# A change to a kernel

A Trainium2 kernel in raw Bass. Each change is traced through the code before it is run; then its result is given, and at the end why.

## The inputs

From the reference program:

~~~python
kernel_name = 'mk_vit_tower_d2_tok_img768_r4_accd10'
~~~

The reference program's inputs, by name, type and shape:

~~~text
x: float32 [4, 3, 224, 224]
L0_tok_conv_w: float32 [192, 3, 4, 4]
L0_tok_conv_b: float32 [192]
L0_tok_k_w: float32 [96, 192]
L0_tok_k_b: float32 [96]
L0_tok_v_w: float32 [96, 192]
L0_tok_v_b: float32 [96]
L0_tok_q_w: float32 [96, 192]
L0_tok_q_b: float32 [96]
L0_tok_proj_w: float32 [192, 96]
L0_tok_proj_b: float32 [192]
L0_attn_Wq: float32 [192, 64]
L0_attn_Wk: float32 [192, 64]
L0_attn_Wv: float32 [192, 192]
L0_attn_Wf: float32 [192, 64]
L0_attn_bf: float32 [64]
L0_attn_Wo: float32 [192, 192]
L0_attn_gamma: float32 [192]
L0_attn_beta: float32 [192]
L0_ffn_w1: float32 [192, 96]
L0_ffn_b1: float32 [96]
L0_ffn_w2: float32 [96, 8]
L0_ffn_b2: float32 [8]
L0_ffn_down_w: float32 [8, 192, 256]
L0_ffn_down_b: float32 [8, 256]
L0_ffn_up_w: float32 [8, 256, 192]
L0_ffn_gamma: float32 [192]
L0_ffn_beta: float32 [192]
L1_attn_w_qkv: float32 [576, 192]
L1_attn_w_proj: float32 [192, 192]
L1_attn_b_proj: float32 [192]
L1_ffn_w_in: float32 [1024, 192]
L1_ffn_g_in: float32 [192]
L1_ffn_w_out: float32 [192, 512]
L1_ffn_g_out: float32 [512]
~~~

## The kernel

This version passes the check below. Parts that the changes do not touch are left out, as marked.

~~~python
from contextlib import ExitStack
import concourse.bass as bass
from concourse import mybir
F32 = mybir.dt.float32
F32R = mybir.dt.float32r
BF16 = mybir.dt.bfloat16
U32 = mybir.dt.uint32
I32 = mybir.dt.int32
ACT = mybir.ActivationFunctionType
ALU = mybir.AluOpType
AX = mybir.AxisListType
B = 4
TOK = 3136
D = 192
KC = 96
T = 112
# ... lines 17 to 55 left out
def mixer_phase(nc, ins, h, bns, eye, held):
    with ExitStack() as ctx:
        sb, ps, sem = allocator(nc, ctx, held)
        conv = sb("conv", [KC, 2, X1])
        wqkv = sb("wqkv", [KC, 3, 2, 96])
# ... lines 61 to 95 left out
        w_in = sem("w_in")
# ... lines 97 to 134 left out
        def _(sp):
            sp.dma_start(conv[:], ins["conv"]).then_inc(w_in, 16)
            sp.dma_start(wqkv[:], ins["wqkv"]).then_inc(w_in, 16)
            sp.dma_start(bqkv[:], ins["bqkv"]).then_inc(w_in, 16)
            sp.dma_start(projT[:], ins["projT"]).then_inc(w_in, 16)
            sp.dma_start(projb[:], ins["projb"]).then_inc(w_in, 16)
            sp.dma_start(e48[:], ins["e48"]).then_inc(w_in, 16)
            sp.dma_start(eye[:], ins["eye"]).then_inc(w_in, 16)
# ... lines 143 to 239 left out
        def _(pe):
            pe.wait_ge(w_in, 16 * 7)
# ... lines 242 to 389 left out
        def _(dve):
            dve.wait_ge(w_in, 16 * 7)
# ... lines 392 to 536 left out
def attend_route_phase(nc, ins, h, bns, mean, rstd, minus, eye, held, gate, slot, shift, tile_e, tile_r, down,
# ... lines 538 to 542 left out
    with ExitStack() as ctx:
# ... lines 544 to 548 left out
        wo = sb("wo", [KC, 2, D])
        betb = sb("betb", [KC, 2, T])
        brow = sb("brow2", [T, D])
        gam = sb("gam", [KC, 2])
        bet = sb("bet", [KC, 2])
        sgn = sb("sgn", [128, 1])
        mask = sb("mask", [T, T])
        ones = sb("ones_scan", [128, CH])
# ... lines 557 to 578 left out
        nT = sb("nT2", [KC, 2, CH])
        w1 = sb("w1_3", [KC, 2, KC])
        b1 = sb("b1_3", [KC, 1])
        w2 = sb("w2_3", [KC + 1, E])
        earlier = sb("before3", [T, T], F32R)
        all_rows = sb("ones3", [T, T], F32R)
        number = sb("number3", [T, E])
        before = sb("before_in3", [T, T])
# ... lines 587 to 592 left out
        xrT = sb("xrT3", [KC, 2, CH])
        r1 = sb("r1", [KC + 1, CH])
# ... lines 595 to 598 left out
        both = sb("both3", [T, TPC, 1])
# ... lines 600 to 619 left out
        pqk = ps("pqk2", [128, 512])
        pff = ps("pff2", [128, 512])
        pvo = ps("pvo2", [T, 2, 512])
        pat = ps("pat2", [T, 512])
        pst = ps("pst2", [128, 512])
        prt = pat[0:KC, 0:CH]
        plg = pat[:, CH:CH + TPC * E]
        prk = pat[:, 0:(TPC + 1) * E]
        names = ("w_in", "w_ready", "brow_mm", "minus_out", "xn_ready", "xtr_mm", "xn_half", "xH_out", "xL_out", "wx_in", "wx_high", "wx_low", "qk_mm", "ff_mm", "v_mm",
# ... lines 629 to 631 left out
        S = {n: sem(f"{n}_2") for n in names}
        route_names = ("w_in", "w_ready", "down_in", "high", "split", "cleared", "ranks_ready", "stat_out", "agg_out", "veps_out", "rstd_out", "off_out",
# ... lines 634 to 642 left out
        def _(sp):
            sp.dma_start(wx[:], ins["wx"]).then_inc(S["wx_in"], 16)
            for dst, name in ((bff, "bff"), (gam, "gam2"),
                              (bet, "bet2"), (sgn, "sgn"), (mask, "mask")):
                sp.dma_start(dst[:], ins[name]).then_inc(S["w_in"], 16)
            sp.dma_start(wo[:], ins["wo2"]).then_inc(S["w_in"], 16)
            for dst, name in ((w1[:], "w1"), (b1[:], "b1"), (w2[:], "w2"), (before[:], "before"),
                              (number[:], "number"), (region[:], "region"), (steps[:], "steps")):
                sp.dma_start(dst, ins[name]).then_inc(R["w_in"], 16)
            for half in range(2):
                sp.dma_start(down[:, :, 2 + half, :].bitcast(F32), ins["down"][:, half]).then_inc(down_in[half], 16)
            sp.wait_ge(R["w_ready"], 2)
# ... lines 655 to 663 left out
            sp.wait_ge(R["filled"], 16 * (2 * E - 1))
        @block.gpsimd
        def _(pool):
            for n, (buf, value) in enumerate(((ones[:], 1.0), (eps5[:], 1e-5), (mhalf[:], -0.5),
                                              (vt[:, :, D:V1], 1.0), (qt[M:128], 0.0), (kt[M:128], 0.0),
                                              (ktok[:, :, M:128], 0.0))):
                nc.gpsimd.memset(buf, value).then_inc(S["w_ready"], 1)
                pool.wait_ge(S["w_ready"], n + 1)
            for n, (buf, value) in enumerate(((r1[KC:KC + 1], 1.0), (zero[:], 0.0))):
                nc.gpsimd.memset(buf, value).then_inc(R["w_ready"], 1)
                pool.wait_ge(R["w_ready"], n + 1)
            def factor(g):
                if g:
                    pool.wait_ge(S["rst_out"], g)
                pool.wait_ge(S["agg_out"], g + 1)
                nc.gpsimd.tensor_tensor(veps[:], agg[:, :, 1], eps5[:], ALU.add).then_inc(S["poolc"], 1)
                pool.wait_ge(S["poolc"], g + 1)
                nc.gpsimd.tensor_tensor(rst[:], veps[:], mhalf[:], ALU.pow).then_inc(S["rst_out"], 1)
            def factor_route(r):
                if r:
                    pool.wait_ge(R["rstd_out"], r)
                pool.wait_ge(R["agg_out"], r + 1)
                nc.gpsimd.tensor_tensor(veps3[:], agg3[:, :, 1], eps5[:], ALU.add).then_inc(R["veps_out"], 1)
                pool.wait_ge(R["veps_out"], r + 1)
                nc.gpsimd.tensor_tensor(rstd[:, r * TPC:(r + 1) * TPC], veps3[:], mhalf[:], ALU.pow).then_inc(
                    R["rstd_out"], 1)
            def scatter(r, tiles):
                if 0 in tiles:
                    pool.wait_ge(R["idx_out"], r + 1)
                for q in tiles:
                    for k in range(2):
                        nc.gpsimd.indirect_dma_start(
                            rows_in, bass.IndirectOffsetOnAxis(ap=idx[r % G3][:, 2 * q + k:2 * q + k + 1], axis=0),
                            xr[r % G3][:, q, :], None).then_inc(scattered[r % G3], 16)
            for g in range(NC + 4):
                if here(g - 4):
                    scatter(g - 4, (0, 1))
                if here(g - 1):
                    factor(g - 1)
                if here(g - 4):
                    scatter(g - 4, (2, 3))
                if here(g - 1):
                    factor_route(g - 1)
                if g == NC + 2:
                    pool.wait_ge(R["high"], 2)
                    nc.gpsimd.memset(down[64:128, :, 3, :].bitcast(F32), 0.0).then_inc(R["cleared"], 1)
                    pool.wait_ge(R["cleared"], 1)
            pool.wait_ge(R["split"], 2)
            for i in range(G3):
# ... lines 713 to 728 stand in the diff
                    pe.wait_ge(R["rT_out"], g - 2)
                for q in range(TPC):
                    for c in range(2):
                        mm = pe.transpose(ptr[:, c, q * T:(q + 1) * T], xn[g % 2][:, q, c * 128:(c + 1) * 128],
                                          eye[0:T, 0:T])
                mm.then_inc(S["xtr_mm"], 1)
            def project(g):
                pe.wait_ge(S["xL_out"], g + 1)
                if g == 0:
                    pe.wait_ge(S["wx_low"], 1)
                for dst, cols, done in ((pff, slice(128, 256), "ff_mm"), (pqk, slice(0, 128), "qk_mm")):
                    steps_ = ((wxh[:, 0, cols], xh[:, 0, :]), (wxh[:, 0, cols], xl[:]), (wxl[:, 0, cols], xh[:, 0, :]),
                              (wxh[:, 1, cols], xh[:, 1, :]), (wxl[:, 1, cols], xh[:, 1, :]))
                    for n, (w, x) in enumerate(steps_):
                        mm = pe.matmul(dst[:, 0:CH], w, x, start=(n == 0), stop=(n == 4))
                    mm.then_inc(S[done], 1)
            def values(g):
                if g:
                    pe.wait_ge(S["hh_out"], g)
                wh, wl = wxh[:, :, 256:256 + D], wxl[:, :, 256:256 + D]
                for q in range(TPC):
                    ts = slice(q * T, (q + 1) * T)
                    steps_ = ((xh[:, 0, ts], wh[:, 0]), (xh[:, 0, ts], wl[:, 0]), (xl[:, ts], wh[:, 0]),
                              (xh[:, 1, ts], wh[:, 1]), (xh[:, 1, ts], wl[:, 1]))
                    for n, (x, w) in enumerate(steps_):
                        mm = pe.matmul(pvo[:, q // 2, (q % 2) * VS:(q % 2) * VS + D], x, w,
                                       start=(n == 0), stop=(n == 4), skip_group_check=True)
                    if q % 2 == 1:
                        mm.then_inc(S["v_mm"], 1)
            def weights(g):
                pe.wait_ge(S["qk_out"], g + 1)
                for q in range(TPC):
                    mm = pe.matmul(pat[:, q * T:(q + 1) * T], kt[:, q * T:(q + 1) * T], qt[:, q * T:(q + 1) * T],
                                   start=True, stop=True)
                mm.then_inc(S["at_mm"], 1)
                for q in range(TPC):
                    mm = pe.transpose(pff[0:T, q * 128:(q + 1) * 128], kt[:, q * T:(q + 1) * T], eye[:])
                mm.then_inc(S["ktr_mm"], 1)
            def attend(g, tiles):
                reset = g % CPI == 0
# ... lines 769 to 774 stand in the diff
                elif g:
                    pe.wait_ge(S["h_out"], g)
                for q in tiles:
                    if g or q:
                        pe.wait_ge(S["snap_out"], g * TPC + q)
                    num = pvo[:, q // 2, (q % 2) * VS:(q % 2) * VS + V1]
                    pe.matmul(pst[:, 0:V1], ktok[:, q, :], vt[:, q, :], start=(reset and q == 0), stop=True,
                              skip_group_check=True).then_inc(S["st_mm"], 1)
                    mm = pe.matmul(num, at[:, q, :], vt[:, q, :], start=True, stop=(reset and q == 0),
                                   skip_group_check=True)
                    if not (reset and q == 0):
                        mm = pe.matmul(num, qt[:, q * T:(q + 1) * T], snap[:, q, :], start=False, stop=True,
                                       skip_group_check=True)
                if TPC - 1 in tiles:
                    mm.then_inc(S["num_mm"], 1)
            def transpose_n(g):
                pe.wait_ge(S["hh_out"], g + 1)
                for q in range(TPC):
                    for c in range(2):
                        mm = pe.transpose(ptr[0:KC, c, q * T:(q + 1) * T], hh[:, q, c * KC:(c + 1) * KC], eye[0:T, 0:T])
                mm.then_inc(S["ntr_mm"], 1)
            def wo_out(g, tiles):
                pe.wait_ge(S["nT_out"], g + 1)
                for q in tiles:
                    if q % 2 == 0 and g + 1 < NC:
                        pe.wait_ge(S["v_out"], 2 * g + 3 + q // 2)
                    for c in range(2):
                        mm = pe.matmul(pvo[:, q // 2, (q % 2) * VS:(q % 2) * VS + D], nT[:, c, q * T:(q + 1) * T],
                                       wo[:, c, :], start=(c == 0), stop=(c == 1), skip_group_check=True)
                    if q % 2 == 1:
                        mm.then_inc(S["wo_mm"], 1)
            def transpose_r(r):
                pe.wait_ge(R["xr_ready"], r + 1)
                pe.wait_ge(S["nT_out"], min(r + 2, NC))
                if r:
                    pe.wait_ge(R["rT_out"], r)
                for q in range(TPC):
                    for c in range(2):
                        mm = pe.transpose(ptr[0:KC, c, q * T:(q + 1) * T], xr[r % G3][:, q, c * KC:(c + 1) * KC],
                                          eye[0:T, 0:T])
                mm.then_inc(R["rtr_mm"], 1)
            def router(r):
                pe.wait_ge(R["rT_out"], r + 1)
                if r:
                    pe.wait_ge(R["rank_out"], r)
                for c in range(2):
                    mm = pe.matmul(prt, w1[:, c, :], xrT[:, c, :], start=(c == 0), stop=(c == 1))
                mm.then_inc(R["r1_mm"], 1)
            def logits(r):
                pe.wait_ge(R["r1_out"], r + 1)
                for q in range(TPC):
                    mm = pe.matmul(plg[:, q * E:(q + 1) * E], r1[:, q * T:(q + 1) * T], w2[:], start=True, stop=True,
                                   skip_group_check=True)
                mm.then_inc(R["lg_mm"], 1)
            def rank(r):
                pe.wait_ge(R["sel_out"], r + 1)
                if here(r + 3):
                    pe.wait_ge(S["at_out"], r + 4)
                out = prk.rearrange("p (q e) -> p q e", e=E)
                one = all_rows[:]
                pe.matmul(out[:, 0:1, :], earlier[:], sel[:, 0:1, :], start=True, stop=True, skip_group_check=True)
                pe.matmul(out[:, 1:TPC + 1, :], one, sel[:, 0:1, :].broadcast_to([T, TPC, E]), start=True, stop=False,
                          skip_group_check=True)
                pe.matmul(out[:, 1:TPC, :], earlier[:], sel[:, 1:TPC, :], start=False, stop=False, skip_group_check=True)
                for q in range(1, TPC):
                    mm = pe.matmul(out[:, q + 1:TPC + 1, :], one,
                                   sel[:, q:q + 1, :].broadcast_to([T, TPC - q, E]), start=False, stop=(q == TPC - 1),
                                   skip_group_check=True)
                mm.then_inc(R["rank_mm"], 1)
# ... lines 844 to 854 stand in the diff
                    rank(g - 3)
                if here(g - 2):
                    transpose_r(g - 2)
                if here(g) and here(g - 1):
                    wo_out(g - 1, (2, 3))
                if here(g):
                    attend(g, (0, 1))
                if here(g + 1):
                    transpose_x(g + 1)
                if here(g - 1) and here(g - 3):
                    rank(g - 3)
                if here(g):
                    attend(g, (2, 3))
                if here(g - 2):
                    router(g - 2)
                if here(g + 1):
                    project(g + 1)
                if here(g):
                    transpose_n(g)
                if here(g - 2):
                    logits(g - 2)
                if here(g + 1):
                    values(g + 1)
                if here(g):
                    wo_out(g, (0, 1))
        @block.scalar
        def _(act):
            nc.scalar.preload_act_table_set("natural_log_exp_and_others")
            act.wait_ge(S["minus_out"], 1)
            def normalise(g, tiles):
                if 0 in tiles and g >= 2:
                    act.wait_ge(S["xtr_mm"], g - 1)
                for q in tiles:
                    t = g * TPC + q
                    ac = nc.scalar.activation(xn[g % 2][:, q, 0:D], h[:, t, :], ACT.Identity, bias=minus[:, t:t + 1],
                                              scale=rstd[:, t:t + 1])
                if TPC - 1 in tiles:
                    ac.then_inc(S["xn_half"], 1)
                    act.wait_ge(S["xn_half"], g + 1)
                    nc.scalar.copy(xn[g % 2][:, :, D:256], xn[g % 2][:, :, 128:D]).then_inc(S["xn_ready"], 1)
            def normalise_route(r, tiles):
                if 0 in tiles:
                    act.wait_ge(R["off_out"], r + 1)
                    if r >= G3:
                        act.wait_ge(scattered[r % G3], 16 * 2 * TPC * (r // G3))
                x = xr[r % G3]
                for q in tiles:
                    t = r * TPC + q
                    ac = nc.scalar.activation(x[:, q, 0:D], h[:, t, :], ACT.Identity, bias=minus[:, t:t + 1],
                                              scale=rstd[:, t:t + 1])
                if TPC - 1 in tiles:
                    ac.then_inc(R["half_out"], 1)
                    act.wait_ge(R["half_out"], r + 1)
                    nc.scalar.copy(x[:, :, D:256], x[:, :, 128:D]).then_inc(R["xr_ready"], 1)
            def take_r(r):
                act.wait_ge(R["rtr_mm"], r + 1)
                nc.scalar.copy(xrT[:, :, :], ptr[0:KC, :, 0:CH]).then_inc(R["rT_out"], 1)
            def take_hidden(r):
                nc.scalar.preload_act_table(ACT.Gelu)
                act.wait_ge(R["r1_mm"], r + 1)
                nc.scalar.activation(r1[0:KC], prt, ACT.Gelu, bias=b1[:]).then_inc(R["r1_out"], 1)
                nc.scalar.preload_act_table_set("natural_log_exp_and_others")
            def take_ex(r):
                act.wait_ge(R["lg_out"], r + 1)
                nc.scalar.activation(ex[:], lg[:], ACT.Exp).then_inc(R["ex_out"], 1)
            def take_n(g):
                act.wait_ge(S["ntr_mm"], g + 1)
                nc.scalar.copy(nT[:, :, :], ptr[0:KC, :, 0:CH]).then_inc(S["nT_out"], 1)
            def gate(g):
                act.wait_ge(S["gate_in"], g + 1)
                nc.scalar.activation(gates[:], gates[:], ACT.Exp, scale=-1.0).then_inc(S["gate_out"], 1)
                act.wait_ge(S["gate_out"], 2 * g + 1)
                nc.scalar.activation(gates[:], gates[:], ACT.Ln, bias=1.0).then_inc(S["gate_out"], 1)
                act.wait_ge(S["elu_in"], g + 1)
                nc.scalar.activation(elu[:], elu[:], ACT.Exp).then_inc(S["elu_out"], 1)
            def values_out(g, i):
                act.wait_ge(S["v_mm"], 2 * g + i + 1)
                nc.scalar.copy(vt[:, 2 * i:2 * i + 2, 0:D],
                               pvo[:, i, 0:2 * VS].rearrange("p (q v) -> p q v", q=2)[:, :, 0:D]).then_inc(
                                   S["v_out"], 1)
            def decay(g):
                act.wait_ge(S["cum_out"], g + 1)
                nc.scalar.activation(dec[:], cum[:], ACT.Exp, scale=sgn[:]).then_inc(S["dec_out"], 1)
            def keys_out(g):
                act.wait_ge(S["ktr_mm"], g + 1)
                nc.scalar.copy(ktok[:, :, 0:M],
                               pff[0:T, 0:TPC * 128].rearrange("p (q m) -> p q m", q=TPC)[:, :, 0:M]).then_inc(
                    S["ktok_out"], 1)
            def high_x(g):
                act.wait_ge(S["xtr_mm"], g + 1)
                nc.scalar.copy(xh[:, :, :], ptr[:, :, 0:CH]).then_inc(S["xH_out"], 1)
            def states(g, tiles):
                for q in tiles:
                    act.wait_ge(S["st_mm"], g * TPC + q + 1)
                    nc.scalar.copy(snap[:, (q + 1) % TPC, :], pst[:, 0:V1]).then_inc(S["snap_out"], 1)
            def high(half):
                act.wait_ge(down_in[half], 16)
                nc.scalar.copy(down[:, :, half, :], down[:, :, 2 + half, :].bitcast(F32)).then_inc(R["high"], 1)
# ... lines 953 to 960 stand in the diff
            for i in range(2):
                values_out(0, i)
            for g in range(NC + 3):
                if here(g):
                    keys_out(g)
                if here(g + 2):
                    normalise(g + 2, (0,))
                if here(g - 2):
                    take_r(g - 2)
                if g == NC:
                    high(0)
                    high(1)
                if here(g + 2):
                    normalise(g + 2, (1,))
                if here(g):
                    states(g, (0,))
                if here(g + 2):
                    normalise(g + 2, (2,))
                if here(g):
                    states(g, (1,))
                if here(g + 2):
                    normalise(g + 2, (3,))
                if here(g + 1):
                    high_x(g + 1)
                if here(g):
                    states(g, (2, 3))
                if here(g - 2):
                    take_hidden(g - 2)
                if here(g + 1):
                    gate(g + 1)
                if here(g):
                    take_n(g)
                if here(g + 1):
                    values_out(g + 1, 0)
                    decay(g + 1)
                if here(g - 2):
                    take_ex(g - 2)
                if here(g - 1):
                    normalise_route(g - 1, (0, 1))
                if here(g + 1):
                    values_out(g + 1, 1)
                if here(g - 1):
                    normalise_route(g - 1, (2, 3))
        @block.vector
# ... lines 1005 to 1025 stand in the diff
                nc.vector.tensor_tensor(xh[64:128, 1, :], ptr[64:128, 1, 0:CH], xh[64:128, 1, :].bitcast(F32),
                                        ALU.subtract).then_inc(S["xL_out"], 1)
            def sums_out(g):
                dve.wait_ge(S["num_mm"], g + 1)
                two = [pvo[:, i, 0:2 * VS].rearrange("p (q v) -> p q v", q=2) for i in range(2)]
                for i in range(2):
                    ts = nc.vector.tensor_scalar(den[:, 2 * i:2 * i + 2, :], two[i][:, :, D:V1], 1e-6, None, ALU.add)
                ts.then_inc(S["hhc"], 1)
                dve.wait_ge(S["hhc"], 3 * g + 1)
                nc.vector.reciprocal(den[:], den[:]).then_inc(S["hhc"], 1)
                dve.wait_ge(S["hhc"], 3 * g + 2)
                for q in range(TPC):
                    ts = nc.vector.tensor_scalar(hh[:, q, :], two[q // 2][:, q % 2, 0:D], den[:, q, :], None, ALU.mult)
                ts.then_inc(S["hh_out"], 1)
            def sums_stats(g, tiles):
                dve.wait_ge(S["hh_out"], g + 1)
                for q in tiles:
                    bs = nc.vector.bn_stats(bn[:, q, :], hh[:, q, :])
                if TPC - 1 in tiles:
                    bs.then_inc(S["hhc"], 1)
            def sums_aggr(g):
                dve.wait_ge(S["hhc"], 3 * g + 3)
                for q in range(TPC):
                    ag = nc.vector.bn_aggr(agg[:, q, :], bn[:, q, :])
                ag.then_inc(S["agg_out"], 1)
            def gate_in(g):
                dve.wait_ge(S["ff_mm"], g + 1)
                nc.vector.tensor_scalar(gates[:], pff[:, 0:CH], bff[:], ZMIN, ALU.add, ALU.max).then_inc(S["gate_in"], 1)
            def elu_in(g):
                dve.wait_ge(S["qk_mm"], g + 1)
                nc.vector.tensor_scalar(elu[:], pqk[:, 0:CH], 0.0, None, ALU.min).then_inc(S["elu_in"], 1)
            def scan(g):
                dve.wait_ge(S["gate_out"], 2 * g + 2)
                nc.vector.tensor_tensor_scan(cum[:], ones[:], gates[:], 0.0 if g % CPI == 0 else tail[:],
                                             ALU.mult, ALU.subtract).then_inc(S["dvec"], 1)
                dve.wait_ge(S["dvec"], 3 * g + 1)
                nc.vector.tensor_copy(tail[:], cum[:, CH - 1:CH]).then_inc(S["dvec"], 1)
                dve.wait_ge(S["dvec"], 3 * g + 2)
                nc.vector.tensor_scalar(cum[:], cum[:], -20.0, 20.0, ALU.max, ALU.min).then_inc(S["cum_out"], 1)
            def elu_out(g):
                dve.wait_ge(S["elu_out"], g + 1)
                nc.vector.scalar_tensor_tensor(elu[:], pqk[:, 0:CH], 0.0, elu[:], ALU.max, ALU.add).then_inc(S["dvec"], 1)
            def q_and_k(g):
                dve.wait_ge(S["dvec"], 3 * g + 3)
                dve.wait_ge(S["dec_out"], g + 1)
                nc.vector.scalar_tensor_tensor(qt[0:M, :], elu[0:M, :], M ** -0.5, dec[0:M, :], ALU.mult, ALU.mult)
                nc.vector.tensor_tensor(kt[0:M, :], elu[M:128, :], dec[M:128, :], ALU.mult).then_inc(S["qk_out"], 1)
            def mask_weights(g):
                dve.wait_ge(S["at_mm"], g + 1)
                nc.vector.tensor_tensor(at[:, :, :], pat[:, 0:CH].rearrange("p (q t) -> p q t", q=TPC),
# ... lines 1076 to 1084 left out
            def add_bias(g):
                dve.wait_ge(S["h_out"], g + 1)
                hs = h[:, g * TPC:(g + 1) * TPC, :]
                nc.vector.tensor_tensor(hs, hs, brow[:].unsqueeze(1).broadcast_to([T, TPC, D]),
# ... lines 1089 to 1098 left out
            def offset(r):
                dve.wait_ge(R["rstd_out"], r + 1)
                ts = slice(r * TPC, (r + 1) * TPC)
                nc.vector.scalar_tensor_tensor(minus[:, ts], agg3[:, :, 0], -1.0, rstd[:, ts], ALU.mult,
# ... lines 1103 to 1126 left out
                link(nc.vector.tensor_tensor(pick[:], number[:].unsqueeze(1).unsqueeze(1).broadcast_to([T, TPC, 2, E]),
                                             which[:, :, 0:2].unsqueeze(3).broadcast_to([T, TPC, 2, E]), ALU.is_equal))
                nc.vector.tensor_tensor(sel[:], pick[:, :, 0, :], pick[:, :, 1, :], ALU.add).then_inc(R["sel_out"], 1)
            def share(r):
                link(nc.vector.scalar_tensor_tensor(both[:], total[:], 1e-8, both[:], ALU.mult, ALU.add))
                link(nc.vector.reciprocal(both[:], both[:]))
                link(nc.vector.tensor_tensor(gate[:, r * TPC:(r + 1) * TPC, :], top[:, :, 0:2],
                                             both[:].broadcast_to([T, TPC, 2]), ALU.mult))
            def take_rank(r):
                dve.wait_ge(R["rank_mm"], r + 1)
                nc.vector.tensor_tensor(pos[:], prk[:, 0:TPC * E].rearrange("p (q e) -> p q e", e=E),
                                        run[:].unsqueeze(1).broadcast_to([T, TPC, E]), ALU.add).then_inc(R["pos_out"], 1)
                dve.wait_ge(R["pos_out"], r + 1)
                nc.vector.tensor_tensor(run[:], prk[:, TPC * E:(TPC + 1) * E], run[:], ALU.add).then_inc(R["rank_out"], 1)
            def places(r):
                link(nc.vector.tensor_tensor(spot[:], pick[:], pos[:].unsqueeze(2).broadcast_to([T, TPC, 2, E]), ALU.mult))
                link(nc.vector.tensor_reduce(row[:], spot[:].rearrange("p q k e -> p (q k) e"), AX.X, ALU.add))
                nc.vector.tensor_copy(idx[r % G3][:], row[:]).then_inc(R["idx_out"], 1)
                link(nc.vector.tensor_copy(slot[:, r * 2 * TPC:(r + 1) * 2 * TPC], row[:]))
            def split_low(half):
                rows = slice(0, 64 if half == 1 else 128)
                dve.wait_ge(R["high"], half + 1)
                lo = down[rows, :, 2 + half, :]
                nc.vector.tensor_tensor(lo, lo.bitcast(F32), down[rows, :, half, :].bitcast(F32),
                                        ALU.subtract).then_inc(R["split"], 1)
            def map_tiles():
                nc.vector.tensor_copy(fill[:], run[0:1]).then_inc(R["map_out"], 1)
                nc.vector.tensor_tensor(count[:], run[:], region[:], ALU.subtract)
                K = TOK * B // CH
                link(nc.vector.tensor_scalar(bound[:], steps[:, 0:K], float(CH), None, ALU.mult))
                link(nc.vector.tensor_tensor(more[:], count[:].unsqueeze(2).broadcast_to([T, E, K]),
                                             bound[:].unsqueeze(1).broadcast_to([T, E, K]), ALU.is_gt))
                link(nc.vector.tensor_reduce(need[:], more[:], AX.X, ALU.add))
                link(nc.vector.tensor_tensor_scan(cumul[:], ones[0:T, 0:E], need[:], 0.0, ALU.mult, ALU.add))
                link(nc.vector.tensor_tensor(past, cumul[0:1].unsqueeze(1).broadcast_to([1, 64, E]),
                                             steps[0:1].unsqueeze(2).broadcast_to([1, 64, E]), ALU.is_le))
                link(nc.vector.tensor_tensor(gone, past, need[0:1].unsqueeze(1).broadcast_to([1, 64, E]), ALU.mult))
                link(nc.vector.tensor_reduce(which_e[:], past, AX.X, ALU.add))
                link(nc.vector.tensor_reduce(gone_t[:], gone, AX.X, ALU.add))
                nc.vector.tensor_scalar(tile_e[:], which_e[:], float(E - 1), None, ALU.min).then_inc(R["map_out"], 1)
                link(nc.vector.tensor_tensor(gone_t[:], steps[0:1], gone_t[:], ALU.subtract))
                link(nc.vector.tensor_scalar(which_e[:], which_e[:], float(REGION), None, ALU.mult))
                nc.vector.scalar_tensor_tensor(tile_r[:], gone_t[:], float(CH), which_e[:], ALU.mult,
                                               ALU.add).then_inc(R["map_out"], 1)
                nc.vector.tensor_scalar(shift[:, 1:E], need[:, 0:E - 1], float(CH), float(REGION), ALU.mult,
                                        ALU.subtract)
            dve.wait_ge(S["wx_high"], 1)
            nc.vector.tensor_tensor(wxl[:, 0], wx[:, 0], wxh[:, 0].bitcast(F32), ALU.subtract)
            nc.vector.tensor_tensor(wxl[64:128, 1], wxh[64:128, 1].bitcast(F32), wxh[64:128, 1].bitcast(F32), ALU.subtract)
# ... lines 1176 to 1186 stand in the diff
            nc.vector.tensor_copy(all_rows[:], ones[0:T, 0:T]).then_inc(R["ranks_ready"], 1)
# ... lines 1188 to 1193 stand in the diff
                    add_out(g - 1, 0)
                if here(g - 3):
                    choose(g - 3)
                if here(g - 1):
                    add_out(g - 1, 1)
                    add_bias(g - 1)
                    take_stats(g - 1)
                if here(g - 3):
                    take_rank(g - 3)
                if here(g + 1):
                    low_x(g + 1)
                if here(g):
                    sums_out(g)
                if here(g - 1):
                    offset(g - 1)
                if here(g - 3):
                    places(g - 3)
                if g == NC + 2:
                    map_tiles()
                if here(g + 1):
                    gate_in(g + 1)
                    elu_in(g + 1)
                if here(g):
                    sums_stats(g, (0, 1))
                if here(g + 1):
                    scan(g + 1)
                    elu_out(g + 1)
                if g >= NC and g - NC < 2:
                    split_low(g - NC)
                if here(g - 2):
                    softmax_head(g - 2)
                if here(g + 1):
                    q_and_k(g + 1)
                if here(g):
                    sums_stats(g, (2, 3))
                    sums_aggr(g)
                if here(g - 3):
                    share(g - 3)
def expert_phases(nc, ins, h, bns, mean, rstd, minus, eye, held, scattered):
    with ExitStack() as ctx:
        sb, ps, sem = allocator(nc, ctx)
        rows_in = nc.dram_tensor("rows_in", [ROWS, 256], F32, kind="Internal").ap()
        rows_out = nc.dram_tensor("rows_out", [NTILE * CH, D], F32, kind="Internal").ap()
        gate = sb("gate3", [T, NT, 2])
        slot = sb("slot3", [T, NT * 2])
        place = sb("place3", [T, NT * 2], U32)
        shift = sb("shift3", [T, E])
        with ExitStack() as inner:
            sbi, _, _ = allocator(nc, inner)
# ... lines 1243 to 1251 left out
def tile_phase(nc, ins, eye, down, slot, place, shift, tile_e, tile_r, rows_in, rows_out, held):
    with ExitStack() as ctx:
# ... lines 1254 to 1269 left out
        py = [ps(f"py3_{i}", [T, 2, 512]) for i in range(2)]
        names = ("w_in", "xtr_mm", "xT_out", "xL_out", "down_mm", "z_out", "zl_out", "up_mm", "y_out", "dvec", "high", "split")
        S = {n: sem(f"{n}_3b") for n in names}
# ... lines 1273 to 1277 left out
        def tiles(eng, tile):
# ... lines 1279 to 1288 left out
        def _(sp):
            sp.dma_start(downb[:], ins["downb"]).then_inc(S["w_in"], 16)
# ... lines 1291 to 1293 left out
            def load(t, i):
                src = rows(rows_in, t)
                if after(t, 2):
                    sp.wait_ge(S["w_in"], 16)
                    sp.wait_ge(S["xtr_mm"], t - 1)
                sp.dma_start(xb[i][:].rearrange("p q d -> p (q d)"), src).then_inc(x_in[i], 16)
            def load_down(t, i):
                e = sp.value_load(tile_e[0:1, bass.ds(t, 1)], min_val=0, max_val=E - 1)
                src = down[:].bitcast(F32)[:, bass.ds(e, 1)].rearrange("p e w d -> p (e w d)")
                if after(t, 2):
                    sp.wait_ge(S["w_in"], 16)
# ... lines 1305 to 1319 left out
            tiles(sp, tile)
# ... lines 1321 to 1323 left out
        def _(pe):
# ... lines 1325 to 1369 left out
            tiles(pe, tile)
            up(NTILE - 1, (NTILE - 1) % 2)
        @block.scalar
        def _(act):
            nc.scalar.preload_act_table(ACT.Gelu)
            act.wait_ge(S["w_in"], 16)
# ... lines 1376 to 1380 left out
            def gelu(t, i):
                e = act.value_load(tile_e[0:1, bass.ds(t, 1)], min_val=0, max_val=E - 1)
                for m in range(2):
                    bias = downb[:, bass.ds(2 * e + m, 1)]
                    act.wait_ge(S["w_in"], 16)
# ... lines 1386 to 1390 left out
            def store(t, i):
                act.wait_ge(S["w_in"], 16)
# ... lines 1393 to 1408 left out
            tiles(act, tile)
# ... lines 1410 to 1412 left out
        def _(pool):
# ... lines 1414 to 1420 left out
            tiles(pool, tile)
        @block.vector
        def _(dve):
# ... lines 1424 to 1464 left out
            tiles(dve, tile)
            take_y(NTILE - 1, (NTILE - 1) % 2, (NTILE - 1) // 2)
def linear_attention_phase(nc, ins, h, bns, rstd, minus, eye, gate, place, rows_out):
# ... lines 1468 to 1472 left out
    with ExitStack() as ctx:
        sb, ps, sem = allocator(nc, ctx)
        gam = sb("gam3", [T, D])
        bet = sb("bet3", [T, D])
# ... lines 1477 to 1514 left out
        pqk = [ps(f"pqk4_{i}", [128, 512]) for i in range(2)]
        pg = [ps(f"pg4_{i}", [128, 512]) for i in range(2)]
        po = ps("po4", [T, 2, 512])
        names = ("e_in", "w_in", "w_ready", "xa_out", "half_out", "acc_out", "stat_out", "agg_out", "veps_out",
# ... lines 1519 to 1522 left out
        S = {n: sem(f"{n}_4") for n in names}
# ... lines 1524 to 1530 left out
        def _(sp):
            sp.dma_start(gam[:], ins["gam3"]).then_inc(S["e_in"], 16)
            sp.dma_start(bet[:], ins["bet3"]).then_inc(S["e_in"], 16)
            for dst, name in ((wT[:], "wT4"), (wq[:], "wq4"), (wpT[:], "wpT4"), (heads[:], "heads"),
                              (wimg[RB:RB + 1, 1, :], "bproj4")):
                sp.dma_start(dst, ins[name]).then_inc(S["w_in"], 16)
        @block.gpsimd
        def _(pool):
            for n, (buf, value) in enumerate(((eps5[:], 1e-5), (mhalf[:], -0.5), (xTB[RB:RB + 1], 1.0),
                                              (wl[64:128, 1, :].bitcast(F32), 0.0))):
                nc.gpsimd.memset(buf, value).then_inc(S["w_ready"], 1)
                pool.wait_ge(S["w_ready"], n + 1)
            def gather_rows(g, tiles):
                if 0 in tiles and g >= 2:
                    pool.wait_ge(S["acc_out"], g - 1)
                for q in tiles:
# ... lines 1547 to 1575 left out
        def _(pe):
            pe.wait_ge(S["w_in"], 16 * NW)
            pe.wait_ge(S["w_ready"], 4)
# ... lines 1579 to 1597 left out
            def q_and_k(g, b, c):
                for m in range(3):
# ... lines 1600 to 1612 left out
                    for n, (w, x) in enumerate(steps):
                        mm = pe.matmul(pqk[m % 2][:, 0:CH], w, x, start=(n == 0), stop=(n == 4))
                    mm.then_inc(S["qk_mm"], 1)
            def map_out(n):
                if n % CPI == 0:
                    pe.wait_ge(S["wi_out"], n // CPI + 1)
                for r in range(2):
                    pe.wait_ge(S["h_out"], 2 * n + r + 1)
                    for i in range(2):
                        ts = slice((2 * r + i) * T, (2 * r + i + 1) * T)
                        dst = po[:, r, i * D:(i + 1) * D]
                        pe.matmul(dst, xTA[:, n % RING, ts], wimg[:, 0, :], start=True, stop=False,
                                  skip_group_check=True)
                        mm = pe.matmul(dst, xTB[:, n % RING, ts], wimg[0:RB + 1, 1, :], start=False, stop=True,
                                       skip_group_check=True)
                    mm.then_inc(S["o_mm"], 1)
            def turn_gram(b):
                pe.wait_ge(S["g_out"], b + 1)
                pe.wait_ge(S["b_sum"], CPI * (b + 1))
                pe.transpose(pqk[1][:, 0:128], gsb[:, 0, D - 128:D], eye[:]).then_inc(S["gt_mm"], 1)
            def two(i, cols):
                return pqk[1][0:ROWS4[i], i * D:i * D + cols]
# ... lines 1635 to 1694 left out
        def _(act):
# ... lines 1696 to 1729 left out
            def magnitudes(g, c, m):
# ... lines 1731 to 1733 left out
                nc.scalar.activation(junk[:], pqk[0][:, 0:CH], ACT.Abs,
# ... lines 1735 to 1757 left out
        def _(dve):
# ... lines 1759 to 1782 left out
            def add_moe(g):
                hs = h[:, g * TPC:(g + 1) * TPC, :]
                dve.wait_ge(S["nrm_out"], g + 1)
                nc.vector.tensor_tensor(yf[:], yf[:], gam[:].unsqueeze(1).broadcast_to([T, TPC, D]),
                                        ALU.mult).then_inc(S["dvec3"], 1)
                nc.vector.tensor_tensor(hs, hs, bet[:].unsqueeze(1).broadcast_to([T, TPC, D]),
# ... lines 1789 to 1822 left out
            def two(i, cols):
                return pqk[1][0:ROWS4[i], i * D:i * D + cols]
# ... lines 1825 to 1829 left out
            def gram_turned(b):
                dve.wait_ge(S["gt_mm"], b + 1)
                nc.vector.tensor_copy(gsb[0:RB, 1, 0:128], pqk[1][128 - RB:128, 0:128]).then_inc(S["gt_out"], 1)
# ... lines 1833 to 1850 left out
            def map_projected(b):
                dve.wait_ge(S["m1_mm"], b + 1)
                for i, r in enumerate(ROWS4):
                    ts = nc.vector.tensor_scalar(m1[0:r, i, :], two(i, D), scale[0:r, i:i + 1], None, ALU.mult)
                ts.then_inc(S["m1_out"], 1)
# ... lines 1856 to 1872 left out
            dve.wait_ge(S["w_in"], 16 * NW)
            split_weights()
            dve.wait_ge(S["e_in"], 32)
            for s in range(-3, NC):
# ... lines 1877 to 1899 left out
                if s >= 0:
                    dve.wait_ge(S["qk_mm"], 3 * s + 2)
                    nc.vector.tensor_reduce(sums[b % 2][:, 1, c:c + 1], pqk[1][:, 0:CH], AX.X, ALU.add,
# ... lines 1903 to 1914 left out
def bit_ffn_phase(nc, ins, h, bns, mean, rstd, var, eye, out):
    HID = 512
    MAGIC = 12582912.0
    with ExitStack() as ctx:
        sb, ps, sem = allocator(nc, ctx)
        win = sb("win5", [KC, 2, 2 * HID])
        wout = sb("wout5", [128, 4, D])
        winq = sb("winq5", [KC, 2, 2 * HID], BF16)
# ... lines 1923 to 1925 left out
        ones = sb("ones5", [128, 128])
# ... lines 1927 to 1937 left out
        xT = sb("xT5", [KC, 2, CH], BF16)
# ... lines 1939 to 1955 left out
        pxt = ps("pxt5", [KC, 2, CH], BF16)
# ... lines 1957 to 1960 left out
        names = ("w_in", "w_ready", "wc", "wsum_mm", "xq_out", "xtr_mm", "xT_out", "in_mm", "up_mm", "sg_out", "y_out", "yg_out",
                 "ssq_out", "r2_in", "r2_out", "gin_in", "yq_out", "ytr_mm", "yT_out", "o_mm", "o_out", "stored", "dvec",
                 "dvec2", "xg_out", "am_out", "fac_in", "fac_out", "poolc", "d2_out", "xr_out", "yr_out", "s2_out", "ya_out")
        S = {n: sem(f"{n}_5") for n in names}
# ... lines 1965 to 1968 left out
        def _(sp):
            sp.dma_start(gin[:], ins["gin5"]).then_inc(S["gin_in"], 16)
            for dst, name in ((win[:], "win5"), (wout[:], "wout5"), (gout[:], "gout5")):
                sp.dma_start(dst, ins[name]).then_inc(S["w_in"], 16)
# ... lines 1973 to 1979 left out
        def _(pool):
            nc.gpsimd.memset(ones[:], 1.0).then_inc(S["w_ready"], 1)
            pool.wait_ge(S["w_ready"], 1)
            nc.gpsimd.memset(mhalf[:], -0.5).then_inc(S["w_ready"], 1)
            pool.wait_ge(S["w_ready"], 2)
            pool.wait_ge(S["w_in"], 16 * NW)
# ... lines 1986 to 1999 left out
        def _(pe):
            pe.wait_ge(S["w_ready"], 2)
            pe.wait_ge(S["wc"], 1)
            pe.matmul(pup[0][:, 0:1], ones[:], wsum[:, 1:2], start=True, stop=True)
            pe.matmul(pga[0][:, 0:1], ones[:], wsum[:, 0:1], start=True, stop=True).then_inc(
                S["wsum_mm"], 1)
            pe.wait_ge(S["w_ready"], 2 + 3)
            def transpose_in(g):
# ... lines 2008 to 2010 left out
                for q in range(TPC):
                    for c in range(2):
                        mm = pe.transpose(pxt[:, c, q * T:(q + 1) * T], xq[:, q, c * KC:(c + 1) * KC], eyeb[0:T, 0:T])
# ... lines 2014 to 2062 left out
        def _(act):
# ... lines 2064 to 2066 left out
            act.wait_ge(S["w_ready"], 2 + 3)
# ... lines 2068 to 2120 left out
        def _(dve):
# ... lines 2122 to 2135 left out
            dve.wait_ge(S["w_ready"], 2)
# ... lines 2137 to 2142 left out
            nc.vector.tensor_tensor(fac[:], fac[:], rstd[:], ALU.mult).then_inc(S["w_ready"], 1)
# ... lines 2144 to 2146 left out
            dve.wait_ge(S["w_in"], 16 * NW)
            link(nc.vector.memset(wsum[:], 0.0))
            link(nc.vector.tensor_reduce(wsum[0:KC, 0:1], win[:], AX.XY, ALU.add, apply_absolute_value=True))
# ... lines 2150 to 2155 left out
            link(nc.vector.tensor_scalar(win[:], win[:], wsc[0:KC, 2:3], MAGIC, ALU.mult, ALU.add))
            link(nc.vector.tensor_scalar(win[:], win[:], MAGIC, 1.0, ALU.subtract, ALU.min))
            nc.vector.tensor_scalar(winq[:], win[:], -1.0, None, ALU.max).then_inc(S["w_ready"], 1)
            link(nc.vector.tensor_scalar(wout[:], wout[:], wsc[:, 3:4], MAGIC, ALU.mult, ALU.add))
            link(nc.vector.tensor_scalar(wout[:], wout[:], MAGIC, 1.0, ALU.subtract, ALU.min))
            nc.vector.tensor_scalar(woutq[:], wout[:], -1.0, None, ALU.max).then_inc(S["w_ready"], 1)
            dve.wait_ge(S["w_ready"], 5)
# ... lines 2163 to 2271 left out
def kernel(**inputs):
# ... lines 2273 to 2278 left out
    x1 = np.ones((B, X1, TOK), np.float32)
# ... lines 2280 to 2289 left out
    lay["conv"] = conv.reshape(2, KC, X1).transpose(1, 0, 2)
    w = np.stack([f["L0_tok_q_w"].T, f["L0_tok_k_w"].T, f["L0_tok_v_w"].T])
    lay["wqkv"] = w.reshape(3, 2, KC, 96).transpose(2, 0, 1, 3)
# ... lines 2293 to 2308 left out
    lay["gam2"] = f["L0_attn_gamma"].reshape(2, KC).T
    lay["bet2"] = f["L0_attn_beta"].reshape(2, KC).T
    lay["sgn"] = np.repeat(np.float32([1.0, -1.0]), 64)[:, None]
    lay["mask"] = np.triu(np.ones((T, T), np.float32))
# ... lines 2313 to 2325 left out
    lay["before"] = np.triu(np.ones((T, T), np.float32), 1)
# ... lines 2327 to 2332 left out
    lay["heads"] = np.kron(np.eye(8, dtype=np.float32), np.ones((16, 16), np.float32))
# ... lines 2334 to 2348 left out
~~~

## The check

Each version is built for the chip and then run in the instruction-level simulator with its race detector on. The run must end, and the outputs must be finite and agree with the reference within bounds. A version can fail by a data race, a semaphore race, a deadlock, NaN or inf, wrong values, a read of memory that it has not written, or a refusal by the build. The simulator fills memory that was never written with NaN and refuses most reads of bytes that still belong to an earlier tile.

## Change 1, to the kernel above

~~~diff
--- before.py
+++ after.py
@@ -713,16 +713,17 @@
                 pool.wait_ge(scattered[i], 16 * 2 * TPC * len(range(i, NC, G3)))
         @block.tensor
         def _(pe):
-            pe.wait_ge(S["w_in"], 16 * 6)
-            pe.wait_ge(S["w_ready"], 8)
-            for c in range(2):
-                mm = pe.matmul(pat[:, 0:D], betb[:, c, :], wo[:, c, :], start=(c == 0), stop=(c == 1))
-            mm.then_inc(S["brow_mm"], 1)
-            pe.wait_ge(S["w_ready"], 9)
-            for c in range(2):
-                mm = pe.matmul(pqk[0:KC, 0:D], ones[0:KC, 0:KC], wo[:, c, :], start=(c == 0), stop=(c == 1))
-            mm.then_inc(S["brow_mm"], 1)
-            pe.wait_ge(S["w_ready"], 10)
+            def bias_row():
+                pe.wait_ge(S["w_in"], 16 * 6)
+                pe.wait_ge(S["w_ready"], 8)
+                for c in range(2):
+                    mm = pe.matmul(pst[0:T, 0:D], betb[:, c, :], wo[:, c, :], start=(c == 0), stop=(c == 1))
+                mm.then_inc(S["brow_mm"], 1)
+            def column_sums():
+                pe.wait_ge(S["w_ready"], 9)
+                for c in range(2):
+                    mm = pe.matmul(pst[0:KC, 256:256 + D], ones[0:KC, 0:KC], wo[:, c, :], start=(c == 0), stop=(c == 1))
+                mm.then_inc(S["brow_mm"], 1)
             def transpose_x(g):
                 pe.wait_ge(S["xn_ready"], g + 1)
                 if here(g - 3):
@@ -769,6 +770,8 @@
                 if 0 in tiles:
                     if g:
                         pe.wait_ge(S["h_half"], g)
+                    if g == 0:
+                        pe.wait_ge(S["w_ready"], 10)
                     pe.wait_ge(S["v_out"], 2 * g + 2)
                     pe.wait_ge(S["ktok_out"], g + 1)
                     pe.wait_ge(S["at_out"], g + 1)
@@ -844,11 +847,14 @@
             transpose_x(0)
             project(0)
             values(0)
+            bias_row()
             pe.wait_ge(R["w_in"], 16 * NR)
             pe.wait_ge(R["ranks_ready"], 1)
             for g in range(NC + 3):
                 if here(g):
                     weights(g)
+                    if g == 0:
+                        column_sums()
                 elif here(g - 1):
                     wo_out(g - 1, (2, 3))
                 if not here(g - 1) and here(g - 3):
@@ -953,8 +959,9 @@
             normalise(0, range(TPC))
             act.wait_ge(S["wx_in"], 16)
             nc.scalar.copy(wxh[:], wx[:]).then_inc(S["wx_high"], 1)
-            act.wait_ge(S["w_ready"], 10)
             high_x(0)
+            act.wait_ge(S["w_in"], 16 * 6)
+            act.wait_ge(S["w_ready"], 7)
             normalise(1, range(TPC))
             gate(0)
             decay(0)
@@ -1005,21 +1012,24 @@
         def _(dve):
             nc.vector.scalar_tensor_tensor(minus[:], mean[:], -1.0, rstd[:], ALU.mult, ALU.mult).then_inc(
                 S["minus_out"], 1)
-            dve.wait_ge(S["w_in"], 16 * 6)
-            dve.wait_ge(S["w_ready"], 7)
-            for c in range(2):
-                ts = nc.vector.tensor_scalar(betb[:, c, :], ones[0:KC, 0:T], bet[:, c:c + 1], None, ALU.mult)
-            ts.then_inc(S["w_ready"], 1)
-            dve.wait_ge(S["brow_mm"], 1)
-            nc.vector.tensor_copy(brow[:], pat[:, 0:D])
-            for c in range(2):
-                ts = nc.vector.tensor_scalar(wo[:, c, :], wo[:, c, :], gam[:, c:c + 1], None, ALU.mult)
-            ts.then_inc(S["w_ready"], 1)
-            dve.wait_ge(S["brow_mm"], 2)
-            for c in range(2):
-                ts = nc.vector.scalar_tensor_tensor(wo[:, c, :], pqk[0:KC, 0:D], -1.0 / D, wo[:, c, :],
-                                                    ALU.mult, ALU.add)
-            ts.then_inc(S["w_ready"], 1)
+            def bias_columns():
+                dve.wait_ge(S["w_in"], 16 * 6)
+                dve.wait_ge(S["w_ready"], 7)
+                for c in range(2):
+                    ts = nc.vector.tensor_scalar(betb[:, c, :], ones[0:KC, 0:T], bet[:, c:c + 1], None, ALU.mult)
+                ts.then_inc(S["w_ready"], 1)
+            def bias_row_out():
+                dve.wait_ge(S["brow_mm"], 1)
+                nc.vector.tensor_copy(brow[:], pst[0:T, 0:D])
+                for c in range(2):
+                    ts = nc.vector.tensor_scalar(wo[:, c, :], wo[:, c, :], gam[:, c:c + 1], None, ALU.mult)
+                ts.then_inc(S["w_ready"], 1)
+            def centre_output():
+                dve.wait_ge(S["brow_mm"], 2)
+                for c in range(2):
+                    ts = nc.vector.scalar_tensor_tensor(wo[:, c, :], pst[0:KC, 256:256 + D], -1.0 / D, wo[:, c, :],
+                                                        ALU.mult, ALU.add)
+                ts.then_inc(S["w_ready"], 1)
             def low_x(g):
                 dve.wait_ge(S["xH_out"], g + 1)
                 nc.vector.tensor_tensor(xl[:], ptr[:, 0, 0:CH], xh[:, 0, :].bitcast(F32), ALU.subtract)
@@ -1176,11 +1186,13 @@
             nc.vector.tensor_tensor(wxl[0:64, 1], wx[0:64, 1], wxh[0:64, 1].bitcast(F32),
                                     ALU.subtract).then_inc(S["wx_low"], 1)
             low_x(0)
+            bias_columns()
             gate_in(0)
             elu_in(0)
             scan(0)
             elu_out(0)
             q_and_k(0)
+            bias_row_out()
             dve.wait_ge(R["w_in"], 16 * NR)
             nc.vector.tensor_copy(run[:], region[:])
             nc.vector.tensor_copy(earlier[:], before[:])
@@ -1188,6 +1200,8 @@
             for g in range(NC + 3):
                 if here(g):
                     mask_weights(g)
+                    if g == 0:
+                        centre_output()
                 if here(g - 3):
                     largest(g - 3)
                 if here(g - 1):
~~~

### Trace

1. The diff in order.
- PE prologue: two inline matmul pairs become `bias_row()` and `column_sums()`. Their outputs move from `pat[:, 0:D]` and `pqk[0:KC, 0:D]` to `pst[0:T, 0:D]` and `pst[0:KC, 256:256 + D]`. The wait `w_ready >= 10` leaves the prologue.
- `attend`: `w_ready >= 10` is added at g = 0.
- PE calls: `bias_row()` comes after `values(0)`, and `column_sums()` after `weights(0)`.
- ACT: `w_ready >= 10` before `high_x(0)` becomes `w_in >= 96` and `w_ready >= 7` after it.
- DVE: the inline setup becomes `bias_columns`, `bias_row_out` and `centre_output`, called after `low_x(0)`, after `q_and_k(0)` and after `mask_weights(0)`. The copy and the centring read `pst`.

2. Shapes and operands. `pst` is [128, 512] fp32, one 2 KiB bank. The bias row takes bytes 0 to 767 on 112 partitions. The column sums take bytes 1024 to 1791 on 96 partitions, since 256 + 192 = 448 <= 512. Both start at partition 0. `betb[:, c, :]` is [96, 112] and `wo[:, c, :]` is [96, 192], so the output is [112, 192]; `ones[0:KC, 0:KC]` gives [96, 192]. Each DVE instruction has at most one PSUM input, which the PSUM page allows, and writes SBUF. Everything is legal.

3. Values of `w_ready`. Pool's first loop has seven memsets, each incrementing and then waiting n+1, which gives 1 to 7. DVE adds 8 in `bias_columns` after its own wait for 7, then 9 in `bias_row_out` and 10 in `centre_output`. Could ACT's new wait for 7 be met by a DVE increment in place of a pool one? No: the first DVE increment stands behind `dve.wait_ge(S["w_ready"], 7)`. `w_in` gets five DMAs from the loop and one for `wo`, so 96 means all six.

4. Is there a cycle in the start-up? The queues run by hand:
- ACT: `minus_out` 1, normalise(0), `wx_in`, `wx_high`, then high_x(0) on `xtr_mm` 1.
- PE: transpose_x(0) on `xn_ready` 1 gives `xtr_mm` 1; project(0) then waits for `xL_out` 1 and `wx_low` 1.
- DVE: `minus_out`, `wx_high` 1, `wx_low` 1, low_x(0) on `xH_out` 1 gives `xL_out` 1. Then bias_columns gives `w_ready` 8.
- PE: project(0) gives `ff_mm` and `qk_mm` 1, values(0) gives `v_mm` 2, and bias_row on 8 gives `brow_mm` 1.
- DVE: gate_in(0) and elu_in(0), then scan(0), elu_out(0) and q_and_k(0), which need ACT's gate(0) and decay(0). ACT reaches those after `w_ready` 7 and normalise(1), whose `xtr_mm` wait applies only at g >= 2. `qk_out` becomes 1.
- DVE: bias_row_out on `brow_mm` 1 gives 9, and later `ranks_ready` becomes 1.
- PE: `ranks_ready` 1, weights(0) on `qk_out` 1 gives `at_mm` 1, and column_sums on 9 gives `brow_mm` 2.
- DVE: mask_weights(0) on `at_mm` 1, then centre_output on `brow_mm` 2 gives 10.
- PE: attend(0, (0, 1)) on 10, `v_out` 2, `ktok_out` 1 and `at_out` 1.
Every wait has a producer that comes earlier in that chain. The increment of `at_out` stands in left-out lines of mask_weights, which the diff does not alter.

5. `pst` between the two products. Can column_sums overwrite, or collide in the bank with, the copy `nc.vector.tensor_copy(brow[:], pst[0:T, 0:D])`? The increment to 9 is on the second `tensor_scalar` behind that copy. The Trainium skill's VectorE page says a following op does not start until the pipe empties, and the queue is strict FIFO, so the copy's read is over when that increment fires. PE starts column_sums only after `pe.wait_ge(S["w_ready"], 9)`. Its `start=True` clears the bits of that bank's quadrants, but the bias row has already been taken and nothing accumulates on it.

6. `pst` between centring and attention. At g = 0 and q = 0 the matmul into `pst[:, 0:V1]` has `start=True`, covering all four quadrants. It stands after `pe.wait_ge(S["w_ready"], 10)`, and 10 comes from the second read of the column sums. At q = 1, `start=False` accumulates on bits that q = 0 set; column_sums was issued before that and cannot clear them. ACT's `states` reads `pst` only after `st_mm` 1, which follows the same wait, so no ACT read meets the DVE read. In a middle trip, g = 13, and in the last, g = 27, the new wait is absent, but the setup has long ended.

7. `wo`. bias_row reads the raw weights after `w_in` 96. DVE scales them by `gam` after `brow_mm` 1. column_sums reads the scaled weights after 9. DVE reads and rewrites them after `brow_mm` 2, which also orders its own earlier scaling write. The first PE use, wo_out(0, (0, 1)), follows attend(0) and hence 10. The arithmetic sequence is the same, so the values are too.

8. `brow` is copied before 9, and `centre_output` waits for `brow_mm` 2, which PE produced after 9. `add_bias(0)` comes in trip g = 1, behind `h_out`. The read is ordered.

9. What did the removed early waits cover?
- `bff` in gate_in(0) and `ones` in scan(0) come after bias_columns, which waits for 96 and 7.
- `mask` is read by DVE later still.
- `sgn` in decay(0) stands behind ACT's new `w_in` wait.
- The zero rows `qt[M:128]` and `kt[M:128]` reach PE through `w_ready` 8 in bias_row, before weights(0).
- `ktok[:, :, M:128]` and the ones column of `vt` are covered by the same wait before attend(0).
- high_x(0) and low_x(0) touch `ptr`, `xh` and `xl`, none of them a pool memset; `eye` is passed in from the earlier phase.
- The split of `wx` follows `wx_high`, which ACT raised after `wx_in`.
- The row `r1[KC]` and `zero` were never ordered by S `w_ready`. For `r1`, factor_route(0) follows those memsets on pool, and `rstd_out`, `off_out` and `xr_ready` lead on to PE.

10. The freed banks. project(0) now writes `pqk` and weights(0) writes `pat` without waiting for 10, but setup no longer reads either one. values(0) writes `pvo` without any g = 0 wait, and no setup code touches it. `pff` is written by project(0) and then by the transposes in weights(0) after `qk_out` 1; DVE's gate_in(0) read precedes that increment.

11. Does DVE holding centre_output before the rest of trip 0 block anything? sums_out(0) and low_x(1) come later on DVE. column_sums needs neither, only 9, and PE's transpose_x(1) and project(1) come after attend(0, (0, 1)). The wait is met.

12. Weighing: no fault appears. The riskiest new access is the shared `pst` bank, where the recurrent state's first matmul follows DVE's read of the column sums. The line `pe.wait_ge(S["w_ready"], 10)` in `attend` closes it, with the wait for 9 closing the first reuse. The forecast is that this version ends with correct values.

Verdict before the run: it passes the check (chance of passing: 92 in 100).

### Result

The version passed the check.

## Why change 1 passed

A near version failed with a data race:

~~~text
PsumBankConflict: PSUM bank conflict (core 0): DVE READ(pst2) and the earlier PE WRITE(pst2) both use PSUM bank 7, partitions 0-31, and nothing orders them: the earlier instruction is PE instruction #4261 and engine DVE is only synchronized with PE instructions through #4260.
Prior Instruction I-6234 :  PE Matmult wait:S[at_out_2]>=1 out=[dt.float32@pst2_set:[[512, 128], [1, 193]]] in=[dt.float32@vt2_set:[[772, 112], [1, 193]], dt.float32@ktok2_set:[[512, 112], [1, 128]]] start_tensor_calc=True stop_tensor_calc=True tile_size=(128, 128) tile_position=(0, 0)  update:S[st_mm_2]++1
[cut]
~~~

From that version to this one:

~~~diff
--- before.py
+++ after.py
@@ -771,4 +771,6 @@
                     if g:
                         pe.wait_ge(S["h_half"], g)
+                    if g == 0:
+                        pe.wait_ge(S["w_ready"], 10)
                     pe.wait_ge(S["v_out"], 2 * g + 2)
                     pe.wait_ge(S["ktok_out"], g + 1)
@@ -797,6 +799,4 @@
             def wo_out(g, tiles):
                 pe.wait_ge(S["nT_out"], g + 1)
-                if g == 0 and 0 in tiles:
-                    pe.wait_ge(S["w_ready"], 10)
                 for q in tiles:
                     if q % 2 == 0 and g + 1 < NC:
~~~

The easiest place to break was PSUM bank 7, which `pst` fills. `column_sums` now writes `pst[0:KC, 256:256 + D]`, DVE's `centre_output()` reads it, and the first state matmul in `attend` then writes `pst[:, 0:V1]`.

DVE calls `mask_weights(0)` before `centre_output()`, so `at_out` at 1 says nothing about that read. The near version waited for `w_ready` 10 only in `wo_out`, after those matmuls. Its message names the state matmul, waiting on `S[at_out_2]>=1`, against a DVE read of `pst2`, synchronised with PE only through #4260. The read is likely `centre_output()`, and #4260 likely the second `column_sums` matmul behind `brow_mm` 2; the DVE instruction is not named.

The passing version puts `pe.wait_ge(S["w_ready"], 10)` ahead of that matmul. The 10 is incremented by DVE's last read of the sums. Columns 0 to 192 and 256 to 447 are disjoint, which does not help: the PSUM page and the message both apply the rule by bank and 32-partition quadrant. Before the change the products lay in `pat` and `pqk`, and PE waited for 10 in its prologue.

The trace in hindsight. The forecast was right. Step 6 decided it: it names the `pst` reuse and the line with 10. The near version's message confirms that this line is needed.

Step 5 quotes "a following op does not start until the pipe empties" without the page's qualification that an op which is not held starts earlier. The strict FIFO queue and the increment on a later DVE instruction are what its closing rests on.

Step 4 took the increment of `at_out` from left-out lines, and step 9's chain through `off_out` also rests on such lines. The pass settles both for the simulator, along with the absence of a start-up cycle. A chip run is not run.

To carry over. When set-up products move into a PSUM bank that the main loop also uses, check that the loop's first write there waits for the last set-up read, even at disjoint columns; a wait on an earlier DVE result does not cover a read issued after it.
